# A change to a kernel

A Trainium2 kernel in raw Bass. Each change is traced through the code before it is run; then its result is given, and at the end why.

## The inputs

From the reference program:

~~~python
kernel_name = 'mk_hybrid_d2_jaxref_r8_9925c2'
~~~

The reference program's inputs, by name, type and shape:

~~~text
L0_attn_a_x: float32 [4, 1024, 128]
L0_attn_a_q_w: float32 [128, 128]
L0_attn_a_k_w: float32 [128, 128]
L0_attn_a_v_w: float32 [128, 128]
L0_attn_a_o_w: float32 [128, 128]
L0_attn_b_Wq: float32 [128, 128]
L0_attn_b_Wk: float32 [128, 128]
L0_attn_b_Wv: float32 [128, 128]
L0_attn_b_Wb: float32 [128, 4]
L0_attn_b_conv_q: float32 [128, 4]
L0_attn_b_conv_k: float32 [128, 4]
L0_attn_b_conv_v: float32 [128, 4]
L0_attn_b_fir_long: float32 [4, 32, 64]
L0_attn_b_fir_short: float32 [4, 32, 5]
L0_attn_b_W1: float32 [144, 128]
L0_attn_b_b1: float32 [128]
L0_attn_b_W2: float32 [128, 4]
L0_attn_b_b2: float32 [4]
L0_attn_b_log_temp: float32 [4]
L0_attn_b_base_bias: float32 [4, 4]
L0_attn_b_conv_residual_logit: float32 [4]
L0_attn_b_rms_w: float32 [32]
L0_attn_b_Wo: float32 [128, 128]
L0_ffn_w_gate: int32 [384, 128]
L0_ffn_w_up: int32 [384, 128]
L0_ffn_w_down: int32 [128, 384]
L1_attn_a_W_in: float32 [776, 128]
L1_attn_a_conv_w: float32 [512, 1, 7]
L1_attn_a_conv_b: float32 [512]
L1_attn_a_dt_bias: float32 [4]
L1_attn_a_A_log: float32 [4]
L1_attn_a_Dp: float32 [4]
L1_attn_a_fc_D_w: float32 [4, 256]
L1_attn_a_norm_w: float32 [256]
L1_attn_a_W_out: float32 [128, 256]
L1_attn_b_Wq: float32 [128, 128]
L1_attn_b_Wk: float32 [128, 128]
L1_attn_b_Wv: float32 [128, 128]
L1_attn_b_Wo: float32 [128, 128]
L1_attn_b_qn_w: float32 [8]
L1_attn_b_kn_w: float32 [8]
L1_ffn_Wq: float32 [128, 128]
L1_ffn_bq: float32 [128]
L1_ffn_Wk: float32 [128, 128]
L1_ffn_bk: float32 [128]
L1_ffn_Wv: float32 [128, 128]
L1_ffn_bv: float32 [128]
L1_ffn_Wo: float32 [128, 128]
L1_ffn_bo: float32 [128]
L1_ffn_router_w: float32 [128, 1]
L1_ffn_router_b: float32 [1]
L1_ffn_W1: float32 [4, 128, 512]
L1_ffn_b1: float32 [4, 512]
L1_ffn_W2: float32 [4, 512, 128]
L1_ffn_b2: float32 [4, 128]
L1_ffn_ln1_g: float32 [128]
L1_ffn_ln1_b: float32 [128]
L1_ffn_ln2_g: float32 [128]
L1_ffn_ln2_b: float32 [128]
~~~

## The kernel

This version passes the check below. Parts that the changes do not touch are left out, as marked.

~~~python
from contextlib import ExitStack
import concourse.bass as bass
from concourse import mybir
F32 = mybir.dt.float32
BF16 = mybir.dt.bfloat16
I32 = mybir.dt.int32
ALU = mybir.AluOpType
ACT = mybir.ActivationFunctionType
AXX = mybir.AxisListType.X
P = 128
B, L, D = 4, 1024, 128
TPB = L // P
NT = B * TPB
NH, HD = 16, 8
GH = 4
NG = NH // GH
NSTEP = B * NG
NBUF = 4
TERMS = 6
SCALE = float(HD) ** -0.5
NEG = -1.0e30
def ds(start, size):
    return bass.ds(start, size)
def wait(e, sem, value):
    if not (isinstance(value, int) and value <= 0):
        e.wait_ge(sem, value)
def alone(e, core):
    e.sem_inc(core.s_alone, 1)
def batches(e):
    yield 0
    with e.Fori(1, B) as b:
        yield b
# ... lines 33 to 40 left out
class Chain:
    def __init__(self, e, sem):
        self.e, self.sem, self.base, self.n = e, sem, 0, 0
    def __call__(self, ins):
        ins.then_inc(self.sem, 1)
        self.n += 1
        return ins
    def sync(self):
        self.e.wait_ge(self.sem, self.base + self.n)
    def at(self, base):
        self.base, self.n = base, 0
class Core:
    def __init__(self, nc, ctx, ins):
        self.nc, self.ctx, self.ins = nc, ctx, ins
        self.layer_ctx = None
        self.s_w, self.n_w = {}, {}
        self.programs = {"tensor": [], "scalar": [], "vector": [], "gpsimd": [], "sync": []}
        self.x = self.sb("x", [P, NT, D], F32)
        self.ident = self.sb("ident", [P, P], F32)
        self.ident_bf = self.sb("ident_bf", [P, P], BF16)
        self.neghalf = self.sb("neghalf", [P, TPB], F32)
        self.ps = ctx.enter_context(nc.psum_tensor("ps", [P, 8, 512], F32))
        self.s_set = self.kept_sem("constants_set")
# ... lines 64 to 67 left out
        self.prev = None
    def sb(self, name, shape, dt, ctx=None):
        return (ctx or self.layer_ctx or self.ctx).enter_context(self.nc.sbuf_tensor(name, shape, dt))
    def kept_sem(self, name):
        return self.ctx.enter_context(self.nc.semaphore(name))
    def sem(self, name):
        s = self.layer_ctx.enter_context(self.nc.semaphore(name))
        self.used.append(s)
        return s
# ... lines 77 to 97 left out
        self.prev = (self.s_clear, k + 1)
    def begin_layer(self):
        self.layer_ctx = ExitStack()
    def load(self, name, tile, key):
        if name not in self.s_w:
            self.s_w[name], self.n_w[name] = self.kept_sem(name + "_w_loaded"), 0
        sem = self.s_w[name]
        self.n_w[name] += 16
        self.add("sync", lambda e: e.dma_start(tile[:], self.ins[key]).then_inc(sem, 16))
    def dram(self, name, shape, dt):
        return self.nc.dram_tensor(name, shape, dt).ap()
    def add(self, engine, fn):
        self.programs[engine].append(fn)
class Norm:
    def __init__(self, core, name, ctx, banks, eps=1e-5):
        self.c, self.banks, self.eps = core, banks, eps
        self.stats = core.sb(name + "_stats", [P, TPB, 6], F32, ctx)
        self.mv = core.sb(name + "_mv", [P, TPB, 2], F32, ctx)
        self.rstd = core.sb(name + "_rstd", [P, TPB], F32, ctx)
        self.xn = core.sb(name + "_xn", [P, TPB, D], F32, ctx)
        self.xT = core.sb(name + "_xT", [P, L], F32, ctx)
        self.s_stats = core.sem(name + "_stats_done")
        self.s_mv = core.sem(name + "_meanvar_ready")
        self.s_eps = core.sem(name + "_eps_added")
        self.s_rstd = core.sem(name + "_rstd_ready")
        self.s_xn = core.sem(name + "_normed")
        self.s_tp = core.sem(name + "_transposed")
# ... lines 125 to 141 left out
    def gpsimd(self, e, b):
        e.wait_ge(self.s_mv, (b + 1) * TPB)
        wait(e, self.s_xn, b * TPB)
        alone(e, self.c)
        e.tensor_scalar(self.rstd[:, :], self.mv[:, :, 1], self.eps, None, ALU.add).then_inc(self.s_eps, 1)
        e.wait_ge(self.s_eps, b + 1)
        e.tensor_tensor(self.rstd[:, :], self.rstd[:, :], self.c.neghalf[:, :], ALU.pow).then_inc(self.s_rstd, 1)
    def tensor(self, e, b):
        e.wait_ge(self.s_xn, (b + 1) * TPB)
        wait(e, self.s_xT, 2 * b)
        for t in range(TPB):
            m = e.transpose(self.c.ps[:, self.banks[t // 4], (t % 4) * P:(t % 4 + 1) * P], self.xn[:, t, :], self.c.ident[:, :])
        m.then_inc(self.s_tp, 1)
    def scalar(self, e, b):
        e.wait_ge(self.s_tp, b + 1)
        for h in range(2):
            e.activation(self.xT[:, h * 512:(h + 1) * 512], self.c.ps[:, self.banks[h], :], ACT.Copy).then_inc(self.s_xT, 1)
# ... lines 159 to 161 left out
        norm = Norm(core, name, ctx, (0, 1))
# ... lines 163 to 165 left out
    prev = core.prev
# ... lines 167 to 171 left out
    s_y = core.sem(name + "_down_ready")
# ... lines 173 to 196 left out
    def scalar(e):
        e.wait_ge(*prev)
        for b in batches(e):
            wait(e, s_up, HC * b)
            norm.scalar(e, b)
            for j in range(HC):
                e.wait_ge(s_gate, HC * b + j + 1)
                wait(e, s_h, HC * b + j)
                e.activation(sil[:, :], c.ps[:, GB[0]:GB[0] + 2, :].rearrange("p a n -> p (a n)"), ACT.Silu, scale=scale).then_inc(s_sil, 1)
                e.wait_ge(s_up, HC * b + j + 1)
                e.activation(up[:, :], c.ps[:, UB[0]:UB[0] + 2, :].rearrange("p a n -> p (a n)"), ACT.Copy, scale=scale).then_inc(s_upc, 1)
# ... lines 208 to 221 left out
    def gpsimd(e):
        e.wait_ge(*prev)
        for b in batches(e):
            norm.gpsimd(e, b)
# ... lines 226 to 229 left out
    core.prev = (s_x, B)
# ... lines 231 to 234 left out
QT = TPB
class Step:
    def __init__(self, u, k):
        self.u, self.k = u, k
        self.v = k if isinstance(u, int) else u * NBUF + k
        self.rounds = k // NBUF if isinstance(u, int) else u + k // NBUF
# ... lines 241 to 251 left out
def split(e, chain, src, parts, rest, core):
    chain(e.tensor_copy(parts[0], src))
    chain.sync()
    chain(e.tensor_tensor(rest, src, parts[0], ALU.subtract))
    chain.sync()
    alone(e, core)
    chain(e.tensor_copy(parts[1], rest))
    chain.sync()
    return chain(e.tensor_tensor(parts[2], rest, parts[1], ALU.subtract))
def attention(core, name, w, bias=None, rms=None, causal=False, v_bias=None):
# ... lines 262 to 266 left out
    prev = core.prev
    qd = c.dram(name + "_q_parts_dram", [3, NSTEP, GH, HD, L], BF16)
    kd = c.dram(name + "_k_parts_dram", [3, NSTEP, GH, HD, L], BF16)
    md = c.dram(name + "_max_parts_dram", [2, 4, GH * QT, 3, 32], BF16)
    ctx = ExitStack()
    o = c.sb(name + "_o", [P, NSTEP, QT, GH * HD], F32, ctx)
    v = c.sb(name + "_v", [P, NSTEP, QT, GH * HD], F32, ctx)
    actx = ExitStack()
    norm = Norm(core, name, actx, (0, 1))
    qf = [c.sb(f"{name}_{n}_full", [P, L], F32, actx) for n in "qk"]
    rest = [c.sb(f"{name}_{n}_rest", [P, L], F32, actx) for n in "qk"]
    parts = [c.sb(f"{name}_{n}_parts", [P, 3, L], BF16, actx) for n in "qk"]
    if rms:
        sq = [c.sb(f"{name}_{n}_squares", [P, L], F32, actx) for n in "qk"]
        mean = [c.sb(f"{name}_{n}_mean", [P, L], F32, actx) for n in "qk"]
        s_ln = [c.sem(f"{name}_{n}_logarithm_ready") for n in "qk"]
        s_sq = [c.sem(f"{name}_{n}_squared") for n in "qk"]
        s_ms = [c.sem(f"{name}_{n}_sums_ready") for n in "qk"]
        s_mean = [c.sem(f"{name}_{n}_mean_copied") for n in "qk"]
        s_rs = [c.sem(f"{name}_{n}_rsqrt_ready") for n in "qk"]
        s_qn = [c.sem(f"{name}_{n}_rmsnormed") for n in "qk"]
    actx.close()
    s_proj = [c.sem(f"{name}_{n}_projected") for n in "qkv"]
    s_qf = [c.sem(f"{name}_{n}_copied") for n in "qk"]
    s_v = c.sem(name + "_v_copied")
    s_split = [c.sem(f"{name}_{n}_split") for n in "qk"]
    s_pw = [c.sem(f"{name}_{n}_parts_written") for n in "qk"]
# ... lines 294 to 368 left out
        src = rest[n] if rms else qf[n]
# ... lines 370 to 382 left out
        ch = [Chain(e, s_split[0]), Chain(e, s_split[1])]
# ... lines 384 to 395 left out
        ch = Chain(e, s_split[1])
# ... lines 397 to 405 left out
    qs = c.sb(name + "_q_stack", [P, NBUF, GH, L], BF16, bctx)
    ks = c.sb(name + "_k_stack", [P, NBUF, GH, L], BF16, bctx)
    pr = c.sb(name + "_probs", [P, 2, GH, L], F32, bctx)
    vs = c.sb(name + "_v_stage", [P, 2, QT, GH, 32], F32, bctx)
    acc = c.sb(name + "_acc", [P, L], F32, bctx)
    mx = c.sb(name + "_max_pieces", [P, GH, QT, 2], F32, bctx)
    nm = c.sb(name + "_negmax", [P, GH * QT], F32, bctx)
    nmt = c.sb(name + "_negmax_t", [P, 32], F32, bctx)
    nmr = c.sb(name + "_negmax_rest", [P, 32], F32, bctx)
    nmp = c.sb(name + "_negmax_parts", [P, 3, 32], BF16, bctx)
    rec = c.sb(name + "_recip", [P, QT, GH], F32, bctx)
    bctx.close()
    s_ld = [c.sem(f"{name}_qk_loaded{i}") for i in range(NBUF)]
# ... lines 419 to 421 left out
    s_pv = c.sem(name + "_pv_done")
    s_acc = c.sem(name + "_acc_copied")
    s_ot = c.sem(name + "_outputs_transposed")
    s_on = c.sem(name + "_outputs_normed")
    s_s = c.sem(name + "_scores_ready")
    s_mx = c.sem(name + "_max_taken")
    s_mch = c.sem(name + "_max_steps")
    s_mw = c.sem(name + "_max_written")
    s_mr = c.sem(name + "_max_rows_ready")
    s_vs = c.sem(name + "_v_staged")
    s_rec = c.sem(name + "_recip_ready")
# ... lines 433 to 439 left out
    for qt in range(QT):
# ... lines 441 to 450 left out
        j, qt, half, k0, k1 = pieces[n]
# ... lines 452 to 465 left out
        kt, j = n // GH, n % GH
# ... lines 467 to 480 left out
    def pv_tensor(e, s, kt, par, halves=(0, 1)):
# ... lines 482 to 487 left out
        for half in halves:
# ... lines 489 to 504 left out
        done = 0
# ... lines 506 to 538 left out
        j, qt, half, k0, k1 = pieces[n]
# ... lines 540 to 556 left out
        src = c.ps[:, 6:8, :].rearrange("p a (t j d) -> p (a t) j d", t=4, j=GH)
# ... lines 558 to 576 left out
    def load(e, s):
        buf = s.k % NBUF
        for dst, src, order in ((qs, qd, Q_PARTS), (ks, kd, K_PARTS)):
            for i, p in enumerate(order):
                e.dma_start(dst[i * HD:(i + 1) * HD, buf, :, :], src[p, ds(s.v, 1)].rearrange("a j d t -> d (a j) t")).then_inc(s_ld[buf], 16)
        if alibi:
            e.dma_start(ks[ROWS:ROWS + BIAS_ROWS, buf, :, :], c.ins["bias_k"][ds(s.v, 1)].rearrange("a r j t -> (a r) j t")).then_inc(s_ld[buf], 16)
    def max_rows(e, s):
        half = s.k % 2
        e.wait_ge(s_mch, MCH * (s.v + 1))
        alone(e, c)
        wait(e, s_mr, 48 * (s.v - 1) if not isinstance(s.v, int) or s.v > 1 else 0)
        alone(e, c)
        e.dma_start(md[half].rearrange("i c r u -> (i c) r u"), nmp[:, :, :]).then_inc(s_mw, 16)
        e.wait_ge(s_mw, 16 * (s.v + 1))
        alone(e, c)
        for r in range(3):
            e.dma_start(qs[KMAX + r:KMAX + r + 1, s.k % NBUF, :, :].rearrange("r j (t i u) -> r (j t) i u", t=QT, i=4),
                        md[half, :, :, r:r + 1, :].rearrange("i c r u -> r c i u")).then_inc(s_mr, 16)
# ... lines 596 to 615 left out
    def attn_vector(e):
        chain = Chain(e, s_mch)
# ... lines 618 to 641 left out
    def attn_sync(e):
# ... lines 643 to 646 left out
        for buf in range(NBUF):
            e.dma_start(ks[KMAX:KEXP, buf, :, :], c.ins["ones3"]).then_inc(s_row, 16)
            if alibi:
                e.dma_start(qs[ROWS:KMAX, buf, :, :], c.ins["bias_q"]).then_inc(s_row, 16)
            else:
                e.dma_start(qs[ROWS:KMAX, buf, :, :], c.ins["zero_rows"]).then_inc(s_row, 16)
                e.dma_start(ks[ROWS:KMAX, buf, :, :], c.ins["zero_rows"]).then_inc(s_row, 16)
# ... lines 654 to 669 left out
    core.add("tensor", attn_tensor)
    core.add("scalar", attn_scalar)
    core.add("vector", attn_vector)
# ... lines 673 to 678 stand in the diff
        on = c.sb(name + "_o_batch", [P, QT, NG, GH * HD], F32, ctx)
        oT = c.sb(name + "_oT", [P, L], F32, ctx)
    octx.close()
    s_on = c.sem(name + "_o_staged")
    s_tp = c.sem(name + "_oT_transposed")
    s_oT = c.sem(name + "_oT_ready")
    s_y = c.sem(name + "_projected_out")
    s_x = c.sem(name + "_residual_ready")
    def gpsimd(e):
        e.wait_ge(*o_ready)
        for b in batches(e):
            wait(e, s_tp, b)
            alone(e, c)
            e.tensor_copy(on[:, :, :, :].rearrange("p t g d -> p g t d"), o[:, ds(b * NG, NG), :, :]).then_inc(s_on, 1)
    def tensor(e):
        e.wait_ge(*o_ready)
        for b in batches(e):
            e.wait_ge(s_on, b + 1)
            wait(e, s_oT, 2 * b)
            for t in range(QT):
                m = e.transpose(c.ps[:, t // 4, (t % 4) * P:(t % 4 + 1) * P], on[:, t, :, :].rearrange("p g d -> p (g d)"), c.ident[:, :])
            m.then_inc(s_tp, 1)
            e.wait_ge(s_oT, 2 * (b + 1))
            wait(e, s_x, b)
            for t in range(QT):
                m = e.matmul(c.ps[:, 2 + t // 4, (t % 4) * P:(t % 4 + 1) * P], oT[:, t * P:(t + 1) * P], wo, start=True, stop=True)
            m.then_inc(s_y, 1)
    def scalar(e):
        e.wait_ge(*o_ready)
        for b in batches(e):
            e.wait_ge(s_tp, b + 1)
            wait(e, s_y, b)
            alone(e, c)
            for k in range(2):
                e.activation(oT[:, k * 512:(k + 1) * 512], c.ps[:, k, :], ACT.Copy).then_inc(s_oT, 1)
    def vector(e):
        e.wait_ge(*o_ready)
        for b in batches(e):
            e.wait_ge(s_y, b + 1)
            xb = c.x[:, ds(b * TPB, TPB), :].rearrange("p t d -> p (t d)")
            e.scalar_tensor_tensor(out=xb, in0=c.ps[:, 2:4, :].rearrange("p a n -> p (a n)"), scalar=1.0,
                                   in1=xb, op0=ALU.mult, op1=ALU.add).then_inc(s_x, 1)
    for n, f in (("gpsimd", gpsimd), ("tensor", tensor), ("scalar", scalar), ("vector", vector)):
        core.add(n, f)
    core.prev = (s_x, B)
# ... lines 724 to 728 left out
def attn_alibi(core, name):
    w = load_weights(core, name, "w_alibi")
    core.mask_q = core.sb("mask_q", [P, P], BF16)
    core.mask_k = core.sb("mask_k", [P, P], BF16)
    core.load(name, core.mask_q, "mask_q")
    core.load(name, core.mask_k, "mask_k")
    ctx, o, ready, _ = attention(core, name, w, causal=True)
    out_proj(core, name, o, ready, ctx, w[:, 3 * P:4 * P])
# ... lines 737 to 744 stand in the diff
    w2 = core.sb(name + "_w2", [P, NE, NF, D], F32)
# ... lines 746 to 753 stand in the diff
        a = a.astype(np.float64)
        out = []
        for _ in range(3):
            p = a.astype(np.float32).astype(bf)
            out.append(p)
            a = a - p.astype(np.float64)
        return out
# ... lines 761 to 767 stand in the diff
    r["mask_q"] = np.where(q[None, :] > q[:, None], NEG, 0.0).astype(bf)
    r["mask_k"] = np.ascontiguousarray(r["mask_q"].T)
    ratio = 2.0 ** (-8.0 / NH)
    slope = np.array([np.float32(ratio ** (i + 1)) for i in range(NH)], np.float64) / SCALE
# ... lines 772 to 774 left out
    rows = np.zeros((NH, 9, L))
# ... lines 776 to 779 left out
DH, DK = 4, 32
CS = 32
# ... lines 782 to 796 left out
DW_ROWS = DW_HM + DH
DM_UP, DM_IN, DM_ID, DM_BD, DM_M = 0, P, 2 * P, 3 * P, 4 * P
DM_C = DM_M + (NLV + 1) * P
def delta(core, name):
# ... lines 801 to 806 left out
    s_w, n_w = core.s_w[name], core.n_w[name]
    prev = core.prev
    H4 = lambda ap, n=P: ap.unsqueeze(1).to_broadcast([P, DH, n])
    with ExitStack() as ctx:
        norm = Norm(core, name, ctx, (0, 1))
        sb = lambda n, shape, dt=F32: c.sb(f"{name}_{n}", shape, dt, ctx)
# ... lines 813 to 816 left out
        sq = sb("squares", [P, 2, L])
# ... lines 818 to 837 left out
        ks = sb("state_step", [P, P])
        ut = sb("u_of_tile", [P, 2, P])
        scr = fl
        mean = sb("branch_means", [P, 4 * 32])
# ... lines 842 to 844 left out
        rows = sb("gate_rows", [P, 64])
        half = sb("neghalf", [P, 32])
        h1 = km[:, 0:2, :]
    S = lambda n: c.sem(f"{name}_{n}")
    s_pj, s_pjc, s_bt = S("projected"), S("projection_copied"), S("beta_ready")
    s_v, s_cv, s_act, s_sq, s_ss, s_ri = S("vector_steps"), S("conv_ready"), S("conv_activated"), S("squares_ready"), S("sums_ready"), S("inverse_norms_ready")
# ... lines 851 to 853 left out
    s_y, s_ym, s_z, s_uw, s_uwc, s_wt, s_wtc = S("ax_ready"), S("ax_masked"), S("xax_ready"), S("uw_ready"), S("uw_copied"), S("w_transposed"), S("wT_copied")
# ... lines 855 to 863 left out
    R = lambda i, n: w[:, DW_ROWS + i:DW_ROWS + i + n]
# ... lines 865 to 1154 left out
        ch = Chain(e, s_v)
# ... lines 1156 to 1252 left out
            def slot(i, s):
                v = st[:, :, :, :].rearrange("p t h (k s) -> p t h k s", s=4)[:, :, :, 2 * i:2 * i + 2, s]
                return v.rearrange("p t h k -> p k (t h)")
# ... lines 1256 to 1320 left out
    def gpsimd(e):
        e.wait_ge(*prev)
        e.wait_ge(s_w, n_w)
        e.memset(half[:, :], -0.5).then_inc(s_hf, 1)
        e.wait_ge(s_hf, 1)
        def rest(b):
            start(e, b)
            e.wait_ge(s_vp, b + 1)
            alone(e, c)
            pool_taps(e, b)
            e.wait_ge(s_ms, b + 1)
            e.tensor_tensor(mean[:, 64:96], mean[:, 32:64], half[:, :], ALU.pow).then_inc(s_rr, 1)
        one_ahead(e, lambda b: norm.gpsimd(e, b), rest)
# ... lines 1334 to 1336 left out
    core.prev = (s_res, B)
# ... lines 1338 to 1342 left out
    w1 = m("W1")
# ... lines 1344 to 1346 left out
    rows = np.concatenate([m("b2"), m("base_bias").reshape(-1), m("log_temp"), m("conv_residual_logit"), np.tile(m("rms_w"), DH)])
# ... lines 1348 to 1356 left out
    full = [(chunk & (i[:, None] < i[None, :])).astype(one), (chunk & (i[:, None] <= i[None, :])).astype(one), np.eye(P, dtype=one), chunk.astype(one)]
# ... lines 1358 to 1362 left out
SI = SH * SP
TAPS = 7
NC_ = TPB
# ... lines 1366 to 1370 left out
MW_ROWS = MW_FD + 2 * SH
MW_N = MW_ROWS + 20 + SI
def mamba(core, name):
# ... lines 1374 to 1377 left out
    s_w, n_w = core.s_w[name], core.n_w[name]
    prev = core.prev
    with ExitStack() as ctx:
        norm = Norm(core, name, ctx, (0, 1))
        sb = lambda n, shape, dt=F32: c.sb(f"{name}_{n}", shape, dt, ctx)
# ... lines 1383 to 1567 left out
    def vector(e):
# ... lines 1569 to 1577 left out
        def rest(b):
# ... lines 1579 to 1615 left out
            for n, (i, d) in enumerate(order):
                ch = chunk(i, d)
# ... lines 1618 to 1646 left out
            xb = c.x[:, ds(b * TPB, TPB), :].rearrange("p t d -> p (t d)")
# ... lines 1648 to 1651 left out
    def gpsimd(e):
        e.wait_ge(*prev)
        e.wait_ge(s_w, n_w)
        def rest(b):
            start(e, b)
            e.wait_ge(s_a, b + 1)
            for n, (i, d) in enumerate(order):
                ch = chunk(i, d)
# ... lines 1660 to 1665 left out
            for n, (i, d) in enumerate(order):
                ch = chunk(i, d)
# ... lines 1668 to 1682 left out
            e.tensor_tensor(ri[:, :], ri[:, :], c.neghalf[:, :], ALU.pow).then_inc(s_ri, 1)
# ... lines 1684 to 1687 left out
def layout_mamba(f, r, np):
# ... lines 1689 to 1695 left out
    wo = m("W_out").T
# ... lines 1697 to 1700 left out
    rows = np.concatenate([m("dt_bias"), m("dt_bias"), m("A_log"), m("A_log"), m("Dp"), m("norm_w")])
    cols += [np.broadcast_to(rows, (P, rows.size))]
    r["w_mamba"] = np.ascontiguousarray(np.concatenate(cols, 1))
    i = np.arange(P)
# ... lines 1705 to 1718 stand in the diff
        hid = c.sb(name + "_hidden", [P, 2, NF, L], F32, ctx)
        ff = c.sb(name + "_ff", [P, TPB, D], F32, ctx)
        weighed = c.sb(name + "_router_products", [P, TPB, D], F32, ctx)
        st = c.sb(name + "_stats2", [P, TPB, 6], F32, ctx)
        mv = c.sb(name + "_mv2", [P, TPB, 2], F32, ctx)
        rs = c.sb(name + "_rstd2", [P, TPB], F32, ctx)
        key = c.sb(name + "_key", [P, TPB], F32, ctx)
        kr = c.sb(name + "_key_rounded", [P, TPB], F32, ctx)
        ki = c.sb(name + "_key_int", [P, TPB], I32, ctx)
# ... lines 1728 to 1747 stand in the diff
                e.tensor_scalar(rs[:, :], mv[:, :, 1], 1e-5, None, ALU.add).then_inc(s_epsd, 1)
                e.wait_ge(s_epsd, 2 * b + k + 1)
# ... lines 1750 to 1761 stand in the diff
            for t in range(QT):
                m = e.matmul(c.ps[:, 2 + t // 4, (t % 4) * P:(t % 4 + 1) * P], oT[:, t * P:(t + 1) * P], wo, start=True, stop=True)
            m.then_inc(s_y, 1)
            e.wait_ge(s_x1, b + 1)
            for t in range(TPB):
# ... lines 1767 to 1772 stand in the diff
                        u = NF * x + j
                        wait(e, s_hr, NE * NF * b + u - 1)
# ... lines 1775 to 1777 left out
                if x > 0:
# ... lines 1779 to 1781 left out
                    for t in range(TPB):
                        for j in range(NF):
                            m = e.matmul(c.ps[:, 2 * (y % 2) + t // 4, (t % 4) * P:(t % 4 + 1) * P], hid[:, y % 2, j, t * P:(t + 1) * P], w2[:, y, j, :],
                                         start=(j == 0), stop=(j == NF - 1))
# ... lines 1786 to 1792 stand in the diff
            for k in range(2):
                e.activation(oT[:, k * 512:(k + 1) * 512], c.ps[:, k, :], ACT.Copy).then_inc(s_oT, 1)
# ... lines 1795 to 1797 left out
            for k in range(2):
                e.activation(x1T[:, k * 512:(k + 1) * 512], c.ps[:, k, :], ACT.Copy).then_inc(s_x1T, 1)
            for x in range(NE):
                for j in range(NF):
# ... lines 1802 to 1807 left out
                    e.activation(hid[:, x % 2, j, :], c.ps[:, bank:bank + 2, :].rearrange("p a n -> p (a n)"), ACT.Relu, bias=b1[:, u:u + 1]).then_inc(s_hr, 1)
    def tiled(row):
        return rows[:, row:row + 1, :].to_broadcast([P, TPB, D])
# ... lines 1811 to 1817 stand in the diff
                chain.sync()
            def layer_norm(src, k):
                for t in range(TPB):
# ... lines 1821 to 1827 left out
                e.wait_ge(s_rs, 2 * b + k + 1)
# ... lines 1829 to 1832 left out
            e.wait_ge(s_y, b + 1)
            e.wait_ge(norm.s_xn, TPB * (b + 1))
# ... lines 1835 to 1872 left out
            xb = c.x[:, ds(b * TPB, TPB), :].rearrange("p t d -> p (t d)")
            e.tensor_tensor(xb, xb, ff[:, :, :].rearrange("p t d -> p (t d)"), ALU.add).then_inc(s_x, 1)
# ... lines 1875 to 1877 left out
        core.add(n, f)
    core.prev = (s_x, B)
def layout_moe(f, r, np):
# ... lines 1881 to 1887 stand in the diff
    r["moe_rows"] = np.ascontiguousarray(np.broadcast_to(np.stack(rows)[None], (P, len(rows), D)))
LAYER_BUILDERS = {'alibi': attn_alibi, 'rmsattn': attn_rms, 'moeattn': attn_moe, 'delta': delta, 'mamba': mamba, 'moe': moe}
LAYOUTS = (layout_attn, layout_delta, layout_mamba, layout_moe, )
LAYERS = ("alibi", "ffn0", "delta", "ffn1", "mamba", "moeattn0", "rmsattn", "moeattn1")
def program(nc, ins, out):
    import numpy as np
    with ExitStack() as ctx:
# ... lines 1895 to 1897 left out
        s_set = core.s_set
# ... lines 1899 to 1903 left out
        def sync_start(e):
            e.dma_start(core.x[:, :, :], ins["x"]).then_inc(s_x, 16)
            e.dma_start(core.ident[:, :], ins["ident"]).then_inc(s_const, 16)
            e.dma_start(wint[:, :], ins["w_int"]).then_inc(s_wi, 16)
        def vector_start(e):
            e.wait_ge(s_const, 16)
            e.tensor_copy(core.ident_bf[:, :], core.ident[:, :]).then_inc(s_set, 1)
# ... lines 1911 to 1930 left out
        prev = core.prev
# ... lines 1932 to 1939 left out
        def _(e):
# ... lines 1941 to 1943 left out
        def _(e):
# ... lines 1945 to 1947 left out
        def _(e):
# ... lines 1949 to 1951 left out
        def _(e):
# ... lines 1953 to 1955 left out
        def _(e):
# ... lines 1957 to 1969 left out
def kernel(**inputs):
# ... lines 1971 to 1975 left out
    feed, ins = {}, {}
    for name, a in arrays.items():
        feed["in_" + name] = a
        ins[name] = nc.dram_tensor("in_" + name, a.shape, mybir.dt.from_np(a.dtype), kind="ExternalInput").ap()
# ... lines 1980 to 1983 left out
~~~

## The check

Each version is built for the chip and then run in the instruction-level simulator with its race detector on. The run must end, and the outputs must be finite and agree with the reference within bounds. A version can fail by a data race, a semaphore race, a deadlock, NaN or inf, wrong values, a read of memory that it has not written, or a refusal by the build. The simulator fills memory that was never written with NaN and refuses most reads of bytes that still belong to an earlier tile.

## Change 1, to the kernel above

~~~diff
--- before.py
+++ after.py
@@ -673,6 +673,440 @@
     core.add("gpsimd", attn_gpsimd)
     core.add("sync", attn_sync)
     return ctx, o, (s_on, NSTEP), s_acc
+PAIR_Q = (0, 1, 2, 0, 1, 0)
+PAIR_K = (0, 0, 0, 1, 1, 2)
+PK, PE_K = 48, 51
+RQ, RK, RP = 3, 3, 6
+LEAD = 28
+UPS = 32
+UPB = UPS * NG
+HSTEP = 16
+NU = NSTEP * UPS
+NHALF = NU // HSTEP
+class Ring:
+    def __init__(self, slots):
+        self.slots, self.at, self.n = slots, {}, 0
+    def put(self, key):
+        self.at[key] = self.n
+        self.n += 1
+    def slot(self, key):
+        return self.at[key] % self.slots
+    def done(self, key):
+        return self.at[key] + 1
+    def free(self, key):
+        return self.at[key] + 1 - self.slots
+class Events:
+    def __init__(self, sides, tail):
+        self.rows = []
+        self.e, self.m = Ring(2), Ring(3)
+        for u in range(-LEAD, NU + tail):
+            for kind, b in sides(u):
+                self.add(kind, b)
+            self.add("unit", u)
+    def add(self, kind, n):
+        self.rows.append((kind, n))
+        if kind in ("xT", "q", "k", "v", "q_sums", "k_sums", "oT"):
+            self.e.put((kind, n))
+        elif kind == "y":
+            self.m.put((kind, n, 0))
+            self.m.put((kind, n, 1))
+        elif kind == "unit":
+            u = n
+            if 0 <= u < NU:
+                self.e.put(("unit", u))
+            if 0 <= u + LEAD < NU:
+                self.m.put(("unit", u + LEAD, 0))
+                self.m.put(("unit", u + LEAD, 1))
+            i = ended_half(u)
+            if i is not None:
+                self.m.put(("out", i))
+def ended_half(u):
+    i = (u - 19) // HSTEP
+    return i if (u - 19) % HSTEP == 0 and 0 <= i < NHALF else None
+def copied_half(u):
+    i = (u - 17) // HSTEP
+    return i if (u - 17) % HSTEP == 0 and 0 <= i < NHALF else None
+def pair_attention(core, name, w, o, bias=None, rms=None, wo=None):
+    c = core
+    prev = core.prev
+    qd = c.dram(name + "_q_terms_dram", [NSTEP, 2, TERMS, 16, L], BF16)
+    kd = c.dram(name + "_k_terms_dram", [NSTEP, 2, TERMS, 16, L], BF16)
+    md = c.dram(name + "_max_parts_dram", [2, 16, 3, 4, 32], BF16)
+    ctx = ExitStack()
+    sb = lambda n, shape, dt=F32: c.sb(f"{name}_{n}", shape, dt, ctx)
+    stats, mv = sb("stats", [P, TPB, 6]), sb("mv", [P, TPB, 2])
+    rstd = sb("rstd", [P, TPB])
+    xn, xT = sb("xn", [P, TPB, D]), sb("xT", [P, L])
+    full = [sb(n + "_full", [P, L]) for n in "qk"]
+    rest = sb("split_rest", [P, L])
+    parts = [sb(n + "_parts", [P, 3, L], BF16) for n in "qk"]
+    if rms:
+        sq = [sb(n + "_squares", [P, L]) for n in "qk"]
+        mean = [sb(n + "_mean", [P, L]) for n in "qk"]
+        eps = sb("eps", [P, 1])
+    v = sb("v", [P, 2, TPB, NH, 16])
+    qs = sb("q_stack", [P, RQ, 2, L], BF16)
+    ks = sb("k_stack", [P, RK, 2, L], BF16)
+    pr = sb("probs", [P, RP, 2, 512])
+    acc = sb("acc", [P, 2, 512])
+    mx = sb("max_pieces", [P, 2, 16, 2])
+    nm = sb("negmax", [P, 2, 32])
+    nmt = sb("negmax_t", [P, 2, 32])
+    nmr = sb("negmax_rest", [P, 32])
+    nmp = sb("negmax_parts", [P, 2, 3, 32], BF16)
+    rec = sb("recip", [P, 4, GH])
+    if wo is not None:
+        oT = sb("oT", [P, L])
+    ctx.close()
+    S = lambda n: c.sem(f"{name}_{n}")
+    s_set, s_zero, s_ones = S("buffers_set"), S("v_cleared"), S("ones_loaded")
+    s_stats, s_mv, s_eps, s_rstd, s_xn = S("stats_done"), S("meanvar_ready"), S("eps_added"), S("rstd_ready"), S("normed")
+    s_ef, s_ed = S("exp_banks_full"), S("exp_banks_done")
+    s_mf, s_md = S("max_banks_full"), S("max_banks_done")
+    s_pv, s_acc, s_rec = S("pv_done"), S("acc_copied"), S("recip_ready")
+    s_nm, s_nmt, s_mch, s_mw = S("negmax_ready"), S("negmax_transposed"), S("max_split_steps"), S("max_written")
+    s_mr = [S(f"max_rows_ready{i}") for i in range(2)]
+    s_ld = [S(f"stacks_loaded{i}") for i in range(RQ)]
+    s_ch, s_pw = [S(n + "_split_steps") for n in "qk"], [S(n + "_parts_written") for n in "qk"]
+    if rms:
+        s_sq, s_rs = [S(n + "_squared") for n in "qk"], S("rsqrt_ready")
+    loaded = (c.s_w[name], c.n_w[name])
+    NSPLIT = 5 if rms else 4
+    NSET = 3 + (rms is not None)
+    PROJ = [("norm", 2), ("xn", 4), ("xT", 14), ("q", 18), ("k", 21), ("v", 24)]
+    if rms:
+        PROJ += [("q_sums", 27), ("k_sums", 29), ("rsqrt", 30)]
+    PROJ += [(f"split{k}", 33 + k) for k in range(2 * NSPLIT)] + [("store", 46)]
+    OUT = [("oT", 6), ("y", 10)] if wo is not None else []
+    def sides(u):
+        for kind, at in PROJ:
+            if u == -LEAD:
+                yield kind, 0
+            elif u > 0 and u % UPB == at and u // UPB + 1 < B:
+                yield kind, u // UPB + 1
+        for kind, at in OUT:
+            if u >= UPB and u % UPB == at:
+                yield kind, u // UPB - 1
+    ev = Events(sides, 20 if wo is None else 24)
+    E, M = ev.e, ev.m
+    def ebank(key):
+        return 2 * E.slot(key)
+    def eflat(key):
+        return c.ps[:, ebank(key):ebank(key) + 2, :].rearrange("p a n -> p (a n)")
+    def mbank(key):
+        return 4 + M.slot(key)
+    def place(u):
+        s, i = u // UPS, u // HSTEP
+        return s, s % RQ, i % 2, u % HSTEP // 2, u % 2
+    def tensor(e):
+        e.wait_ge(*prev)
+        e.wait_ge(*loaded)
+        e.wait_ge(s_set, NSET)
+        def take_e(key):
+            wait(e, s_ed, E.free(key))
+        def take_m(key):
+            wait(e, s_md, M.free(key))
+        def unit(u):
+            m = u + LEAD
+            if 0 <= u < NU:
+                s, buf, half, kt, pair = place(u)
+                if u % HSTEP == 0:
+                    i = u // HSTEP
+                    e.wait_ge(s_mr[i % 2], 64 * (i // 2 + 1))
+                key = ("unit", u)
+                take_e(key)
+                for r in range(2):
+                    R = slice(64 * r, 64 * r + PE_K)
+                    ins = e.matmul(c.ps[:, ebank(key) + r, :], ks[R, buf, pair, kt * P:(kt + 1) * P], qs[R, buf, pair, half * 512:half * 512 + 512], start=True, stop=True)
+                ins.then_inc(s_ef, 1)
+            if 0 <= m < NU:
+                s, buf, half, n, pair = place(m)
+                qt, kh = half * 4 + n // 2, n % 2
+                if m % UPS == 0:
+                    e.wait_ge(s_ld[buf], 64 * (s // RQ + 1))
+                for r in range(2):
+                    R = slice(64 * r, 64 * r + PK)
+                    key = ("unit", m, r)
+                    take_m(key)
+                    e.matmul(c.ps[:, mbank(key), :], qs[R, buf, pair, qt * P:(qt + 1) * P], ks[R, buf, pair, kh * 512:kh * 512 + 512], start=True, stop=True).then_inc(s_mf, 1)
+            if u % 2 and 0 <= u - 3 < NU:
+                pv(u - 3)
+            i = ended_half(u)
+            if i is not None:
+                key = ("out", i)
+                e.wait_ge(s_acc, i + 1)
+                take_m(key)
+                for t in range(4):
+                    ins = e.transpose(c.ps[:, mbank(key), t * P:(t + 1) * P], acc[:, i % 2, t * P:(t + 1) * P], c.ident[:, :])
+                ins.then_inc(s_mf, 1)
+        def pv(u):
+            s, buf, half, kt, pair = place(u)
+            b, g = s // NG, s % NG
+            e.wait_ge(s_ed, E.done(("unit", u + 1)))
+            if kt == 0:
+                wait(e, s_acc, u // HSTEP)
+                e.wait_ge(s_ed, E.done(("v", b)))
+            for j in range(GH):
+                ins = e.matmul(c.ps[32 * j:32 * j + 16, 7, :], v[:, b % 2, kt, GH * g + j, :], pr[:, (u + j // 2) % RP, j % 2, :],
+                               start=(kt == 0), stop=(kt == TPB - 1), skip_group_check=True)
+            ins.then_inc(s_pv, 1)
+        def transposes(key, src):
+            take_e(key)
+            for t in range(TPB):
+                ins = e.transpose(c.ps[:, ebank(key) + t // 4, (t % 4) * P:(t % 4 + 1) * P], src(t), c.ident[:, :])
+            ins.then_inc(s_ef, 1)
+        def wide(key, weights, src):
+            take_e(key)
+            for k in range(2):
+                ins = e.matmul(c.ps[:, ebank(key) + k, :], weights, src[:, k * 512:(k + 1) * 512], start=True, stop=True)
+            ins.then_inc(s_ef, 1)
+        for kind, n in ev.rows:
+            if kind == "unit":
+                unit(n)
+            elif kind == "xT":
+                e.wait_ge(s_xn, TPB * (n + 1))
+                transposes((kind, n), lambda t: xn[:, t, :])
+            elif kind in ("q", "k"):
+                i = "qk".index(kind)
+                e.wait_ge(s_ed, E.done(("xT", n)))
+                wide((kind, n), w[:, i * P:(i + 1) * P], xT)
+            elif kind == "v":
+                take_e((kind, n))
+                for t in range(TPB):
+                    ins = e.matmul(c.ps[:, ebank((kind, n)) + t // 4, (t % 4) * P:(t % 4 + 1) * P], xT[:, t * P:(t + 1) * P], w[:, 2 * P:3 * P], start=True, stop=True)
+                ins.then_inc(s_ef, 1)
+            elif kind in ("q_sums", "k_sums"):
+                i = "qk".index(kind[0])
+                e.wait_ge(s_sq[i], n + 1)
+                wide((kind, n), c.head_ones, sq[i])
+            elif kind == "oT":
+                e.wait_ge(s_md, M.done(("out", 2 * NG * (n + 1) - 1)))
+                transposes((kind, n), lambda t: o[:, n, t, :])
+            elif kind == "y":
+                e.wait_ge(s_ed, E.done(("oT", n)))
+                for k in range(2):
+                    key = (kind, n, k)
+                    take_m(key)
+                    for t in range(4):
+                        T = slice((4 * k + t) * P, (4 * k + t + 1) * P)
+                        ins = e.matmul(c.ps[:, mbank(key), t * P:(t + 1) * P], oT[:, T], wo, start=True, stop=True)
+                    ins.then_inc(s_mf, 1)
+    def scalar(e):
+        e.wait_ge(*prev)
+        e.wait_ge(*loaded)
+        e.wait_ge(s_set, NSET)
+        def unit(u):
+            if 0 <= u < NU:
+                e.wait_ge(s_ef, E.done(("unit", u)))
+                wait(e, s_pv, (u - RP) // 2 + 1)
+                e.activation(pr[:, u % RP, :, :].rearrange("p a n -> p (a n)"), eflat(("unit", u)), ACT.Exp, scale=SCALE).then_inc(s_ed, 1)
+            i = copied_half(u)
+            if i is not None:
+                e.wait_ge(s_pv, 8 * (i + 1))
+                if i >= 2:
+                    e.wait_ge(s_mf, M.done(("out", i - 2)))
+                e.activation(acc[:, i % 2, :], c.ps[:, 7, :], ACT.Copy).then_inc(s_acc, 1)
+        for kind, n in ev.rows:
+            if kind == "unit":
+                unit(n)
+            elif kind == "xT":
+                e.wait_ge(s_ef, E.done((kind, n)))
+                e.activation(xT[:, :], eflat((kind, n)), ACT.Copy).then_inc(s_ed, 1)
+            elif kind in ("q", "k"):
+                i = "qk".index(kind)
+                e.wait_ge(s_ef, E.done((kind, n)))
+                wait(e, s_ch[i], NSPLIT * n)
+                if rms:
+                    e.activation(sq[i][:, :], eflat((kind, n)), ACT.Square).then_inc(s_sq[i], 1)
+                    e.activation(full[i][:, :], eflat((kind, n)), ACT.Copy, scale=rms[0][:, i:i + 1]).then_inc(s_ed, 1)
+                else:
+                    e.activation(full[i][:, :], eflat((kind, n)), ACT.Identity, bias=bias[:, i:i + 1]).then_inc(s_ed, 1)
+            elif kind == "v":
+                e.wait_ge(s_ef, E.done((kind, n)))
+                if n >= 2:
+                    e.wait_ge(s_pv, 64 * (n - 1))
+                e.activation(v[:, n % 2, :, :, 0:HD], eflat((kind, n)).rearrange("p (t h d) -> p t h d", t=TPB, d=HD), ACT.Copy).then_inc(s_ed, 1)
+            elif kind in ("q_sums", "k_sums"):
+                i = "qk".index(kind[0])
+                e.wait_ge(s_ef, E.done((kind, n)))
+                wait(e, s_ch[i], NSPLIT * (n - 1) + 1)
+                e.activation(mean[i][:, :], eflat((kind, n)), ACT.Ln, scale=1.0 / HD, bias=eps[:, 0:1]).then_inc(s_ed, 1)
+            elif kind == "rsqrt":
+                for i in range(2):
+                    e.wait_ge(s_ed, E.done(("qk"[i] + "_sums", n)))
+                    e.activation(mean[i][:, :], mean[i][:, :], ACT.Exp, scale=-0.5).then_inc(s_rs, 1)
+            elif kind == "oT":
+                e.wait_ge(s_ef, E.done((kind, n)))
+                if n:
+                    e.wait_ge(s_mf, M.done(("y", n - 1, 1)))
+                e.activation(oT[:, :], eflat((kind, n)), ACT.Copy).then_inc(s_ed, 1)
+    def vector(e):
+        e.wait_ge(*prev)
+        e.wait_ge(*loaded)
+        e.memset(c.ps[:, 7, :], 0.0).then_inc(s_set, 1)
+        e.memset(nm[:, :, :], 0.0).then_inc(s_set, 1)
+        e.wait_ge(s_set, NSET)
+        def negate(j):
+            e.wait_ge(s_md, M.done(("unit", HSTEP * j + HSTEP - 1, 1)))
+            wait(e, s_nmt, j - 1)
+            e.tensor_reduce(nm[:, j % 2, 0:16], mx[:, j % 2, :, :], AXX, ALU.max, negate=True).then_inc(s_nm, 1)
+        def turn(j):
+            e.wait_ge(s_nm, j + 1)
+            wait(e, s_mch, 4 * (j - 1))
+            e.transpose(nmt[:, j % 2, :], nm[:, j % 2, :]).then_inc(s_nmt, 1)
+        def unit(u):
+            m = u + LEAD
+            j = m // HSTEP - 1
+            if 0 <= m < NU:
+                s, buf, half, n, pair = place(m)
+                for r in range(2):
+                    key = ("unit", m, r)
+                    e.wait_ge(s_mf, M.done(key))
+                    if n == 0 and pair == 0 and r == 0:
+                        wait(e, s_nm, m // HSTEP - 1)
+                    e.tensor_reduce(mx[:, m // HSTEP % 2, 8 * r + 4 * pair + n // 2, n % 2:n % 2 + 1], c.ps[:, mbank(key), :], AXX, ALU.max).then_inc(s_md, 1)
+            if 0 <= j < NHALF and m % HSTEP == 0:
+                negate(j)
+            if 0 <= j < NHALF and m % HSTEP == 1:
+                turn(j)
+            i = ended_half(u)
+            if i is not None:
+                key = ("out", i)
+                e.wait_ge(s_mf, M.done(key))
+                if i:
+                    e.wait_ge(s_md, M.done(("out", i - 1)))
+                src = c.ps[:, mbank(key), :].rearrange("p (t j d) -> p t j d", t=4, j=GH)
+                e.reciprocal(rec[:, :, :], src[:, :, :, HD]).then_inc(s_rec, 1)
+                e.wait_ge(s_rec, i + 1)
+                b, g, half = i // 8, i % 8 // 2, i % 2
+                dst = o[:, b, 4 * half:4 * half + 4, 32 * g:32 * g + 32].rearrange("p t (j d) -> p t j d", j=GH)
+                e.tensor_tensor(dst, src[:, :, :, 0:HD], rec[:, :, :].unsqueeze(3).to_broadcast([P, 4, GH, HD]), ALU.mult).then_inc(s_md, 1)
+        for kind, n in ev.rows:
+            if kind == "unit":
+                unit(n)
+            elif kind == "norm":
+                for t in range(TPB):
+                    e.bn_stats(stats[:, t, :], c.x[:, n * TPB + t, :]).then_inc(s_stats, 1)
+                e.wait_ge(s_stats, (n + 1) * TPB)
+                wait(e, s_xn, TPB * n)
+                for t in range(TPB):
+                    e.bn_aggr(mv[:, t, :], stats[:, t, :]).then_inc(s_mv, 1)
+            elif kind == "y":
+                for k in range(2):
+                    key = (kind, n, k)
+                    e.wait_ge(s_mf, M.done(key))
+                    xb = c.x[:, n * TPB + 4 * k:n * TPB + 4 * k + 4, :].rearrange("p t d -> p (t d)")
+                    e.scalar_tensor_tensor(out=xb, in0=c.ps[:, mbank(key), :], scalar=1.0, in1=xb, op0=ALU.mult, op1=ALU.add).then_inc(s_md, 1)
+    def gpsimd(e):
+        e.wait_ge(*prev)
+        e.memset(v[:, :, :, :, :], 0.0).then_inc(s_zero, 1)
+        e.wait_ge(s_zero, 1)
+        ch = [Chain(e, s_ch[0]), Chain(e, s_ch[1])]
+        cm = Chain(e, s_mch)
+        def max_split(j):
+            e.wait_ge(s_nmt, j + 1)
+            if j >= 2:
+                e.wait_ge(s_mw, 64 * (j - 1))
+            cm.at(4 * j)
+            split(e, cm, nmt[:, j % 2, :], [nmp[:, j % 2, i, :] for i in range(3)], nmr[:, :], c)
+        def split_step(n, i, k):
+            src, chain = full[i][:, :], ch[i]
+            part = [parts[i][:, r, :] for r in range(3)]
+            if k == 0:
+                chain.at(NSPLIT * n)
+                e.wait_ge(s_ed, E.done(("qk"[i], n)))
+                if rms:
+                    e.wait_ge(s_rs, 2 * n + i + 1)
+                    chain(e.tensor_tensor(src, src, mean[i][:, :], ALU.mult))
+                    return
+            k -= NSPLIT - 4
+            chain.sync()
+            if k == 0:
+                wait(e, s_pw[i], 96 * n)
+                chain(e.tensor_copy(part[0], src))
+            elif k == 1:
+                if i:
+                    e.wait_ge(s_ch[0], NSPLIT * (n + 1))
+                elif n:
+                    e.wait_ge(s_ch[1], NSPLIT * n)
+                chain(e.tensor_tensor(rest[:, :], src, part[0], ALU.subtract))
+            elif k == 2:
+                chain(e.tensor_copy(part[1], rest[:, :]))
+            else:
+                chain(e.tensor_tensor(part[2], rest[:, :], part[1], ALU.subtract))
+        e.memset(v[:, :, :, :, HD:HD + 1], 1.0).then_inc(s_set, 1)
+        if rms:
+            e.memset(eps[:, :], rms[1]).then_inc(s_set, 1)
+        e.wait_ge(s_set, NSET)
+        for kind, n in ev.rows:
+            if kind == "unit":
+                m = n + LEAD
+                if m % HSTEP == 1 and 0 <= m // HSTEP - 1 < NHALF:
+                    max_split(m // HSTEP - 1)
+            elif kind == "norm":
+                e.wait_ge(s_mv, (n + 1) * TPB)
+                e.tensor_scalar(rstd[:, :], mv[:, :, 1], 1e-5, None, ALU.add).then_inc(s_eps, 1)
+                e.wait_ge(s_eps, n + 1)
+                e.tensor_tensor(rstd[:, :], rstd[:, :], c.neghalf[:, :], ALU.pow).then_inc(s_rstd, 1)
+            elif kind == "xn":
+                e.wait_ge(s_rstd, n + 1)
+                if n:
+                    e.wait_ge(s_ef, E.done(("xT", n - 1)))
+                for t in range(TPB):
+                    e.tensor_scalar(xn[:, t, :], c.x[:, n * TPB + t, :], mv[:, t, 0:1], rstd[:, t:t + 1], ALU.subtract, ALU.mult).then_inc(s_xn, 1)
+            elif kind.startswith("split"):
+                split_step(n, int(kind[5:]) // NSPLIT, int(kind[5:]) % NSPLIT)
+    def sync(e):
+        e.wait_ge(*prev)
+        for buf in range(RK):
+            for r in range(2):
+                e.dma_start(ks[64 * r + PK:64 * r + PE_K, buf, :, :], c.ins["ones3"][:, 0:2, :]).then_inc(s_ones, 16)
+        e.wait_ge(s_ones, 96)
+        def load(s):
+            buf, b = s % RQ, s // NG
+            if s >= RQ:
+                e.wait_ge(s_ef, E.done(("unit", UPS * (s - RQ) + UPS - 1)))
+            for i in range(2):
+                e.wait_ge(s_pw[i], 96 * (b + 1))
+            for r in range(2):
+                for dst, src in ((qs, qd), (ks, kd)):
+                    e.dma_start(dst[64 * r:64 * r + PK, buf, :, :], src[s, r].rearrange("i (d a) t -> (i d) a t", a=2)).then_inc(s_ld[buf], 16)
+        def max_rows(j):
+            buf, half, par = j // 2 % RQ, j % 2, j % 2
+            e.wait_ge(s_mch, 4 * (j + 1))
+            if j >= 2:
+                e.wait_ge(s_mr[par], 64 * (j // 2))
+            for i in range(4):
+                e.dma_start(md[par, :, :, i], nmp[32 * i:32 * i + 16, par, :, :]).then_inc(s_mw, 16)
+            e.wait_ge(s_mw, 64 * (j + 1))
+            for r in range(2):
+                for pair in range(2):
+                    k = 8 * r + 4 * pair
+                    e.dma_start(qs[64 * r + PK:64 * r + PE_K, buf, pair, half * 512:half * 512 + 512].rearrange("r (t q) -> r t q", t=4),
+                                md[par, k:k + 4].rearrange("t r i u -> r t (i u)")).then_inc(s_mr[par], 16)
+        for kind, n in ev.rows:
+            if kind == "unit":
+                m = n + LEAD
+                if m % HSTEP == 1 and 0 <= m // HSTEP - 1 < NHALF:
+                    max_rows(m // HSTEP - 1)
+                if n == -LEAD:
+                    for s in range(RQ):
+                        load(s)
+                if n > 0 and n % UPS == 1 and n // UPS + RQ - 1 < NSTEP:
+                    load(n // UPS + RQ - 1)
+            elif kind == "store":
+                for i, (dst, order) in enumerate(((qd, PAIR_Q), (kd, PAIR_K))):
+                    e.wait_ge(s_ch[i], NSPLIT * (n + 1))
+                    for k, p in enumerate(order):
+                        e.dma_start(dst[n * NG:(n + 1) * NG, :, k].rearrange("g r m t -> (g r) m t"), parts[i][:, p, :]).then_inc(s_pw[i], 16)
+    core.add("tensor", tensor)
+    core.add("scalar", scalar)
+    core.add("vector", vector)
+    core.add("gpsimd", gpsimd)
+    core.add("sync", sync)
+    if wo is not None:
+        core.prev = (s_md, M.done(("y", B - 1, 1)))
+    return s_md, M.done(("out", NHALF - 1))
 def out_proj(core, name, o, o_ready, octx, wo):
     c = core
     with ExitStack() as ctx:
@@ -737,8 +1171,8 @@
 def attn_rms(core, name):
     w = load_weights(core, name, "w_rms")
     core.head_ones = w[:, 4 * P:5 * P]
-    ctx, o, ready, _ = attention(core, name, w, rms=(w[:, 5 * P:5 * P + 2], 1.1920929e-07))
-    out_proj(core, name, o, ready, ctx, w[:, 3 * P:4 * P])
+    o = core.sb(name + "_o", [P, B, TPB, D], F32)
+    pair_attention(core, name, w, o, rms=(w[:, 5 * P:5 * P + 2], 1.1920929e-07), wo=w[:, 3 * P:4 * P])
 def attn_moe(core, name):
     w = load_weights(core, name, "w_moe")
     w1 = core.sb(name + "_w1", [P, NE, NF * P], F32)
@@ -746,8 +1180,11 @@
     rows = core.sb(name + "_rows", [P, 7 + NE, D], F32)
     for tile, key in ((w1, "moe_w1"), (w2, "moe_w2"), (rows, "moe_rows")):
         core.load(name, tile, key)
-    ctx, o, ready, _ = attention(core, name, w, bias=w[:, 4 * P:4 * P + 2], v_bias=rows[:, VB, :])
-    moe(core, name, o, ready, ctx, w, w1, w2, rows)
+    o = core.sb(name + "_o", [P, B, TPB, D], F32)
+    ready = pair_attention(core, name, w, o, bias=w[:, 4 * P:4 * P + 2])
+    moe(core, name, o, ready, w, w1, w2, rows)
+def pair_order(np):
+    return np.arange(D).reshape(NG, 2, 2, HD).transpose(0, 2, 3, 1).reshape(D)
 def layout_attn(f, r, np):
     bf = mybir.dt.np(BF16)
     def parts(a):
@@ -761,7 +1198,9 @@
     r["w_alibi"] = np.concatenate([f("L0_attn_a_" + n + "_w") for n in "qkvo"], 1)
     ones = np.kron(np.eye(NH), np.ones((HD, HD))).astype(np.float32)
     col = lambda n: np.tile(f(n), NH)[:, None]
-    r["w_rms"] = np.concatenate([f("L1_attn_b_W" + n).T for n in "qkvo"] + [ones, col("L1_attn_b_qn_w"), col("L1_attn_b_kn_w")], 1)
+    turn = pair_order(np)
+    wq, wk, wv, wo = [f("L1_attn_b_W" + n).T for n in "qkvo"]
+    r["w_rms"] = np.concatenate([wq[:, turn], wk[:, turn], wv, wo, ones[turn][:, turn], col("L1_attn_b_qn_w")[turn], col("L1_attn_b_kn_w")[turn]], 1)
     r["zero_rows"] = np.zeros((17, GH, L), bf)
     r["ones3"] = np.ones((3, GH, L), bf)
     q = np.arange(P)
@@ -1705,14 +2144,13 @@
     r["triangles"] = np.ascontiguousarray(np.stack([i[:, None] < i[None, :], i[:, None] > i[None, :], np.ones((P, P), bool)], 1).astype(np.float32))
 NE, NF = 4, 4
 VB, OB, G1, B1, G2, B2, RW = range(7)
-def moe(core, name, o, o_ready, octx, w, w1, w2, rows):
+def moe(core, name, o, o_ready, w, w1, w2, rows):
     c = core
     wo = w[:, 3 * P:4 * P]
     b1 = w[:, 4 * P + 2:4 * P + 2 + NE * NF]
     rb = w[:, 4 * P + 18:4 * P + 19]
     with ExitStack() as ctx:
         norm = Norm(core, name + "_post", ctx, (0, 1))
-        on = c.sb(name + "_o_batch", [P, QT, NG, GH * HD], F32, ctx)
         oT = c.sb(name + "_oT", [P, L], F32, ctx)
         x1 = c.sb(name + "_x1", [P, TPB, D], F32, ctx)
         x1T = c.sb(name + "_x1T", [P, L], F32, ctx)
@@ -1728,20 +2166,16 @@
         kg = c.sb(name + "_key_above", [P, TPB], F32, ctx)
         kq = c.sb(name + "_key_quarter", [P, TPB], F32, ctx)
         mask = c.sb(name + "_mask", [P, NE, TPB], F32, ctx)
-    octx.close()
     S = lambda n: c.sem(f"{name}_{n}")
-    s_on, s_tp, s_oT, s_y = S("o_staged"), S("oT_transposed"), S("oT_ready"), S("projected_out")
+    s_ob, s_tp, s_oT, s_y = S("out_bias_ready"), S("oT_transposed"), S("oT_ready"), S("projected_out")
     s_dv, s_var, s_rs, s_epsd = S("vector_steps"), S("variances_ready"), S("rstd2_ready"), S("eps2_added")
     s_x1, s_x1t, s_x1T = S("x1_ready"), S("x1_transposed"), S("x1T_ready")
     s_h, s_hr, s_e, s_ea, s_x = S("hidden_ready"), S("hidden_activated"), S("expert_out_ready"), S("expert_out_added"), S("residual_ready")
     DV = 118
     def gpsimd(e):
         e.wait_ge(*o_ready)
-        for b in batches(e):
+        for b in range(B):
             norm.gpsimd(e, b)
-            wait(e, s_tp, b)
-            alone(e, c)
-            e.tensor_copy(on[:, :, :, :].rearrange("p t g d -> p g t d"), o[:, ds(b * NG, NG), :, :]).then_inc(s_on, 1)
             for k in range(2):
                 e.wait_ge(s_var, 2 * b + k + 1)
                 alone(e, c)
@@ -1750,12 +2184,12 @@
                 e.tensor_tensor(rs[:, :], rs[:, :], c.neghalf[:, :], ALU.pow).then_inc(s_rs, 1)
     def tensor(e):
         e.wait_ge(*o_ready)
-        for b in batches(e):
-            e.wait_ge(s_on, b + 1)
+        e.matmul(c.ps[:, 4, 0:P], w[:, 4 * P + 19:5 * P + 19], wo, start=True, stop=True).then_inc(s_ob, 1)
+        for b in range(B):
             wait(e, s_oT, 2 * b)
             wait(e, s_x1T, 2 * b)
             for t in range(QT):
-                m = e.transpose(c.ps[:, t // 4, (t % 4) * P:(t % 4 + 1) * P], on[:, t, :, :].rearrange("p g d -> p (g d)"), c.ident[:, :])
+                m = e.transpose(c.ps[:, t // 4, (t % 4) * P:(t % 4 + 1) * P], o[:, b, t, :], c.ident[:, :])
             m.then_inc(s_tp, 1)
             e.wait_ge(s_oT, 2 * (b + 1))
             wait(e, s_ea, NE * b)
@@ -1767,6 +2201,7 @@
                 m = e.transpose(c.ps[:, t // 4, (t % 4) * P:(t % 4 + 1) * P], x1[:, t, :], c.ident[:, :])
             m.then_inc(s_x1t, 1)
             e.wait_ge(s_x1T, 2 * (b + 1))
+            e.wait_ge(s_ob, 2)
             for x in range(NE + 1):
                 if x < NE:
                     for j in range(NF):
@@ -1786,7 +2221,7 @@
                     m.then_inc(s_e, 1)
     def scalar(e):
         e.wait_ge(*o_ready)
-        for b in batches(e):
+        for b in range(B):
             e.wait_ge(s_tp, b + 1)
             wait(e, s_y, b)
             alone(e, c)
@@ -1811,7 +2246,10 @@
     def vector(e):
         e.wait_ge(*o_ready)
         chain = Chain(e, s_dv)
-        for b in batches(e):
+        e.wait_ge(s_ob, 1)
+        e.tensor_tensor(rows[:, OB, :], rows[:, OB, :], c.ps[:, 4, 0:P], ALU.add).then_inc(s_ob, 1)
+        e.wait_ge(s_ob, 2)
+        for b in range(B):
             chain.at(DV * b)
             def step(ins):
                 chain(ins)
@@ -1881,7 +2319,9 @@
     m = lambda n: f("L1_ffn_" + n)
     col = lambda a: a.reshape(-1, 1)
     b1 = m("b1").reshape(NE * NF, P).T
-    r["w_moe"] = np.concatenate([m("Wq"), m("Wk"), m("Wv"), m("Wo"), col(m("bq")), col(m("bk")), b1, np.broadcast_to(m("router_b"), (P, 1))], 1)
+    turn = pair_order(np)
+    r["w_moe"] = np.concatenate([m("Wq")[:, turn], m("Wk")[:, turn], m("Wv"), m("Wo"), col(m("bq")[turn]), col(m("bk")[turn]), b1,
+                                 np.broadcast_to(m("router_b"), (P, 1)), np.broadcast_to(col(m("bv")), (P, P))], 1)
     r["moe_w1"] = np.ascontiguousarray(m("W1").transpose(1, 0, 2))
     r["moe_w2"] = np.ascontiguousarray(m("W2").reshape(NE, NF, P, D).transpose(2, 0, 1, 3))
     rows = [m("bv"), m("bo"), m("ln1_g"), m("ln1_b"), m("ln2_g"), m("ln2_b"), m("router_w")[:, 0]] + list(m("b2"))
~~~

### Trace

1. Hunks in order.
   - `pair_attention` and the `Ring`/`Events` helpers are new. E ring: 2 slots on banks 0-3. M ring: 3 slots on banks 4-6. Bank 7 holds PV. `qs`/`ks` have 3 buffers, `pr` 6, and `acc`, `mx`, `nm`, `nmt`, `nmp` and `v` 2 each. New semaphores include `s_ef/s_ed`, `s_mf/s_md`, `s_mr[2]`, `s_ld[3]` and `s_pw[2]`.
   - `attn_rms` and `attn_moe` call it with `o` of [P, B, TPB, D].
   - `layout_attn` and `layout_moe` permute the q/k columns by `pair_order`; `w_moe` gains P columns holding `bv`.
   - `moe` drops `on`, `s_on` and `octx`, adds `s_ob` with a bias matmul in bank 4, and unrolls its batch loops.

2. Do the ring counts follow increment order? `Events.add("unit", u)` puts E(u), M(m,0), M(m,1), then `out`. The tensor `unit` increments `s_ef`, `s_mf`, `s_mf`, then `s_mf` for `out`. Vector increments `s_md` for the two reduces, then for `out`. `negate` and `turn` use `s_nm` and `s_nmt`, so they do not disturb the count. `y` takes two M keys before its unit, and vector makes two `s_md` increments. `free` = at+1-slots: the fourth M entry (at=3) waits `s_md >= 1`. The rings agree.

3. PSUM. The K=51 matmuls for r=0 and r=1 use row tiles 0 and 64 and write `ebank + r`, so different banks. The K=48 pair uses two consecutive M slots, also different banks. PV writes partitions 32j..32j+15 of bank 7, one quadrant per j. The Trainium skill's PSUM page says `first_mm` clears bank × quadrant, so the four accumulations stay apart. The other partitions of bank 7 come from vector's memset, which every tensor access follows through `s_set >= NSET`. NSET is 3 plain (two vector memsets, one gpsimd) and 4 with `eps`. Closed.

4. `pr` and `acc`. Exp of u waits `s_pv >= (u-6)//2+1`: u=6 needs 1, which is pv(0), the reader of slots 0 and 1. u=511 needs 253, which is pv(504), covering units 504 and 505. Good. The copy of half 0 at u=17 waits `s_pv >= 8`; pv(14) is issued at u=17 and needs only unit 15's exp. pv(16) at u=19 waits `s_acc >= 1`. The last half, 31, is copied at u=513 and ended at 515, inside 512+20. `oT`/`y` for batch 3 fall at 518 and 522, inside 512+24. No cycle here.

5. Max path. `negate(0)` runs at m=16, `turn(0)` at m=17, gpsimd splits into four `s_mch` steps, and sync waits `4 * (j + 1)`. The block transpose gives nmt[32i+c, u] = nm[32i+u, c], with c = 8r+4·pair+t. `md[par, :, :, i]` takes [16,3,32]. The read `md[par, k:k + 4]` gives [3,4,128] for `qs[64r+48:64r+51]`. Each half adds 64 to `s_mr[j % 2]`; tensor waits `64 * (i // 2 + 1)`. Max rows of half j come at u=16j-11, before the tensor's wait at u=16j. Columns 16-31 of `nm` come from its memset. Reuse of `nmp` waits `s_mw >= 64*(j-1)`, and reuse of `md` waits `s_mr[par]`. Closed.

6. Stack loads, first trips. At `n == -LEAD`:
   `for s in range(RQ): load(s)`
   loads s = 0, 1, 2 into buffers 0, 1, 2. The steady rule is
   `if n > 0 and n % UPS == 1 and n // UPS + RQ - 1 < NSTEP: load(n // UPS + RQ - 1)`.
   With UPS=32 and RQ=3: n=33 gives 1+2=3, right; n=65 gives 4; n=417 gives 15, the last. And n=1? 1 > 0, 1 % 32 == 1, 0+2 = 2 < 16, so `load(2)` is called again. Does any guard stop it? In `load`, `if s >= RQ` is false for s=2, so there is no `s_ef` wait, and `s_pw[i] >= 96` is already met. The four DMAs go out a second time into `qs` and `ks` buffer 2.

7. Is the second load(2) ordered after the first? Between them on sync is `max_rows(0)` at n=-11. It waits `s_mch >= 4` and `s_mw >= 64`. The chain behind `s_mch` reaches tensor units m up to 17, whose only stack wait is `s_ld[0]`; even m=32, issued at u=4, takes `s_ld[1]`. Nothing waits on `s_ld[2]` before m=64. Both loads sit on one queue, but the Trainium skill's DMA page says two DMAs through the same engine are not ordered and only the completion semaphore orders them. Two writes to partitions 0-47 and 64-111 of buffer 2 are therefore likely unordered. The bytes are equal, but the accesses would still race.

8. The readers of buffer 2. At m=64 tensor does `e.wait_ge(s_ld[buf], 64 * (s // RQ + 1))`, that is 64. Eight DMAs now give up to 128, so 64 can be met by the first load or by a mixture. The matmul reading `qs[R, 2, ...]` is not ordered with the duplicate's writes. For s=5 (m=160) the wait is 128, already reached from the duplicates, before load(5), issued at n=97, need have landed. That is a second unordered read, and every later user of buffer 2 (8, 11, 14) is one round short as well. In time, late data could also give wrong values, but the unordered writes of step 7 come earlier.

9. Projection. q `full` reuse waits `s_ch[i] >= NSPLIT*n`. `rest` is shared: k waits `s_ch[0]` at NSPLIT*(n+1), and q of the next batch waits `s_ch[1]`. `v[:, n % 2]` waits `s_pv >= 64*(n-1)`, which is 64 PVs per batch. `xT` is overwritten only after `s_ef` of xT(n), which follows v(n-1) on tensor. `parts` waits `s_pw >= 96n`. These close.

10. `moe`. The bias matmul contracts `bv` broadcast over columns with `wo`, so every row is bv@Wo, added to `rows[:, OB, :]`. Vector waits `s_ob >= 1`, tensor waits 2 before the hidden-unit matmuls; bank 4 is then free. The columns 4P+19..5P+19 match the extended `w_moe`. The wait on `s_on` goes together with its producer. Vector reads bank 4 from PSUM as its only PSUM input. No fault found.

11. Ranking. The repeated `load(2)` at n=1 is met on every schedule, in `rmsattn` and in `moeattn`, whichever runs first. Its first consequence is likely a pair of unordered DMA writes to the same SBUF, followed by matmul reads whose wait does not cover them. The ambiguous `s_ld[2]` count is the same fault seen as a semaphore race, and is the alternative report. The forecast is a data race.

Verdict before the run: it fails with a data race (chance of passing: 6 in 100).

### Result

The version passed the check. It also gave the right result on a Trainium2 chip.

## Why change 1 passed

A near version deadlocked:

~~~text
DeadlockException: Deadlock detected!
simulate(): machine quiescent with 25 timeline(s) still parked — deadlock:
  core 0 I-1019: parked on SemWait { wait: SyncWait { sync_type: semaphore, id: 176, ant_name: Some("rmsattn_max_split_steps"), wait_mode: sem_ge_imm, wait_value: Some(5), wait_reg: None }, receive_overhead_ns: 0 }
  core 0 I-23567: parked on SemWait { wait: SyncWait { sync_type: semaphore, id: 183, ant_name: Some("rmsattn_max_banks_full"), wait_mode: sem_ge_imm, wait_value: Some(57), wait_reg: None }, receive_overhead_ns: 7 }
[cut]
~~~

From that version to this one:

~~~diff
--- before.py
+++ after.py
@@ -953,5 +953,5 @@
         def turn(j):
             e.wait_ge(s_nm, j + 1)
-            wait(e, s_mch, NSPLIT * (j - 1))
+            wait(e, s_mch, 4 * (j - 1))
             e.transpose(nmt[:, j % 2, :], nm[:, j % 2, :]).then_inc(s_nmt, 1)
         def unit(u):
@@ -1008,5 +1008,5 @@
             if j >= 2:
                 e.wait_ge(s_mw, 64 * (j - 1))
-            cm.at(NSPLIT * j)
+            cm.at(4 * j)
             split(e, cm, nmt[:, j % 2, :], [nmp[:, j % 2, i, :] for i in range(3)], nmr[:, :], c)
         def split_step(n, i, k):
@@ -1074,5 +1074,5 @@
         def max_rows(j):
             buf, half, par = j // 2 % RQ, j % 2, j % 2
-            e.wait_ge(s_mch, NSPLIT * (j + 1))
+            e.wait_ge(s_mch, 4 * (j + 1))
             if j >= 2:
                 e.wait_ge(s_mr[par], 64 * (j // 2))
~~~

The deadlock risk is the count on `s_mch`. `split` makes four chained increments, so `max_split(j)` raises the semaphore to 4(j+1). `cm.at(4 * j)`, `4 * (j - 1)` and `4 * (j + 1)` all use that unit.

The near version used `NSPLIT`, which is 5 under `rms`. `max_rows(0)` then waited for 5 while only 4 had come: the parked `Some(5)`. `s_mr[0]` never rose, so tensor stopped at u=0 before unit m=28. Units 0 to 27 fill 56 max banks, and vector parked at 57. In `moeattn0`, which precedes it in `LAYERS`, `NSPLIT` is 4 and the counts agree.

The repeated `load(2)` at n=1 is real, and it rewrites equal bytes. Its writes precede `max_rows(1)` on sync, and tensor waits for that half's `s_mr[1]` at u=16, before reading buffer 2 at u=36. `load(5)` (n=97) likewise precedes `max_rows(8)` (n=117), which tensor awaits at u=128, before m=160 at u=132.

This orders everything because each `max_rows` waits for `s_mw` before it issues its `s_mr` DMAs: an engine's increment lands only after that engine's earlier writes, and the `s_mw` transfers, of 16 partitions each, use all 16 engines. The checker likely assumes so; no message states it. The DMA skill page says completion is not FIFO per issuing engine, so a later DMA on fewer engines than the loads would not show by itself that they had landed.

The trace in hindsight. Steps 7 and 8 went wrong as a forecast. The double call of `load(2)` was counted rightly, but the wait for `s_mw >= 64` that step 7 names between the two calls was not weighed: it shows that the first `load(2)` had landed. It was assumed without checking that nothing but a DMA's own semaphore shows that it has landed, and that `s_ld[buf]` was the only wait between the writes and the matmul.

The printed `e.wait_ge(s_mr[i % 2], 64 * (i // 2 + 1))` would have shown a later transfer from the same queue awaited before both suspect reads, and that even the short count for s=5 has about 35 units between issue and use. The writes carry equal bytes, so a duplicate that lands before `load(5)` changes no value; wrong values needed a transfer into buffer 2 that landed late, such as `load(5)`. Step 11 was right that the repeated `load(2)` is met on every schedule, since the call is unconditional; its next sentence, that matmul reads follow "whose wait does not cover them", left out the `s_mr` waits and did not settle what the checker reports.

Step 5 counted four `s_mch` steps against `4 * (j + 1)` correctly, but did not ask what `NSPLIT` would do there. The passing version still has the duplicate load and the early-met `s_ld[2]` counts.

To carry over. When a prefetch is issued twice or its semaphore runs a round early, look for a later DMA on the same queue, on at least the prefetch's engines, whose full count is awaited, before forecasting a checker failure. When two split chains differ in length, check each wait against its own chain's increments.
